# A change to a kernel

A Trainium2 kernel in raw Bass. Each change is traced through the code before it is run; then its result is given, and at the end why.

## The inputs

From the reference program:

~~~python
kernel_name = 'mk_early_fusion_d1_tok_img768_r4_c4f79b'
~~~

The reference program's inputs, by name, type and shape:

~~~text
x: float32 [4, 3, 96, 96]
txt: float32 [4, 512, 192]
L0_tok_curve: int32 [256, 2]
L0_tok_proj_w: float32 [192, 3]
L0_tok_proj_b: float32 [192]
L0_attn_Wq: float32 [192, 768]
L0_attn_Wk: float32 [192, 768]
L0_attn_Wv: float32 [192, 384]
L0_attn_Wg: float32 [192, 384]
L0_attn_Wo: float32 [384, 192]
L0_attn_gn_weight: float32 [384]
L0_attn_gn_bias: float32 [384]
L0_ffn_P: float32 [8, 192, 16]
L0_ffn_C: float32 [8, 64, 16]
L0_ffn_W1: float32 [8, 64, 16, 32]
L0_ffn_b1: float32 [8, 64, 32]
L0_ffn_W2: float32 [8, 64, 32, 16]
L0_ffn_b2: float32 [8, 64, 16]
L0_ffn_G1: float32 [128, 64]
L0_ffn_g1b: float32 [64]
L0_ffn_G2: float32 [64, 192]
L0_ffn_g2b: float32 [192]
~~~

## The kernel

This version passes the check below. Parts that the changes do not touch are left out, as marked.

~~~python
from contextlib import ExitStack
import concourse.bass as bass
from concourse import mybir
F32 = mybir.dt.float32
BF16 = mybir.dt.bfloat16
I32 = mybir.dt.int32
ALU = mybir.AluOpType
ACT = mybir.ActivationFunctionType
AXX = mybir.AxisListType.X
P = 128
B, CIN, IMG = 4, 3, 96
NPATCH, TXT, D = 256, 512, 192
D2 = D - P
T = NPATCH + TXT
CH = T // P
TILES = B * CH
PAIRS = TILES // 2
H, DQK, DV = 6, 128, 64
QK = H * DQK
HV = H * DV
VP = HV // P
S, R, M, TOPK, HID, GH = 8, 16, 64, 4, 32, 64
BLK = 512
# ... lines 24 to 29 stand in the diff
EPS = 1e-5
def ds(start, size):
    return bass.ds(start, size)
def fused_layer(nc, t):
    out = t["out"]
    w1_parts = nc.dram_tensor("w1_parts", (3, P, M * HID), BF16, kind="Internal").ap()
    b1_parts = nc.dram_tensor("b1_parts", (3, P, P), BF16, kind="Internal").ap()
    z_parts = nc.dram_tensor("z_parts", (3, P, B * T), BF16, kind="Internal").ap()
    w_parts = nc.dram_tensor("w_parts", (3, S * M, B * T), BF16, kind="Internal").ap()
    with ExitStack() as ctx:
        def alloc(stack, name, shape, dt=F32):
# ... lines 41 to 45 left out
        h = sb("h", [P, TILES + 2, D])
        ident = sb("ident", [P, P])
        stats = sb("stats", [P, TILES + 2, 6])
        mean = sb("mean", [P, TILES + 2])
        rstd = sb("rstd", [P, TILES + 2])
        gns = sb("gns", [P, TILES, VP, 6])
        lns = sb("lns", [P, 4, TILES + 2])
        with ExitStack() as region:
            oT = alloc(region, "oT", [P, TILES, VP, P])
            gate = alloc(region, "gate", [P, TILES, VP, P])
        with ExitStack() as region:
# ... lines 57 to 60 left out
            sc = alloc(region, "sc", [P, S, M + 4])
            mr = alloc(region, "mr", [P, S, M + 4])
            dist = alloc(region, "dist", [P, S * M + S * TOPK])
            taken = alloc(region, "taken", [P, S, M])
            wn = alloc(region, "wn", [P, S, M])
        gap = ctx.enter_context(nc.sbuf_tensor("region_one", [P, 2 * TILES * VP * P], F32))
        with ExitStack() as region:
            wcat = alloc(region, "wcat", [P, 2, 2 * QK + 2 * HV])
            rope = alloc(region, "rope", [P, CH, 4, P])
            oscale = alloc(region, "oscale", [P, CH, VP, P])
            vscale = alloc(region, "vscale", [P, CH, H])
# ... lines 72 to 92 left out
        w1st = sb("w1st", [P, S, M * HID], BF16)
# ... lines 94 to 97 left out
        cblk = sb("cblk", [P, S * M])
# ... lines 99 to 117 left out
        norm = sb("norm", [P, 2, S])
# ... lines 119 to 121 left out
        w1f = sb("w1f", [P, M * HID])
        w1p = sb("w1p", [P, 3, M * HID], BF16)
# ... lines 124 to 133 left out
        block = ctx.enter_context(nc.Block())
        names = ("ld_img ld_text ld_attn ld_late ld_w1 ld_scr st_w1 st_z zero hot seen picked_s pix_t pixt_s img image "
                 "st1 ln_var ln_std ln_done xn_d xn_t xn_e "
                 "q0 q1 k0 k1 v0 v1 g0 g1s rq0 rq1 rk0 rk1 ve0 ve1 ge0 ge1 aq0 aq1 ak0 ak1 tq0 tq1 tk0 tk1 "
                 "eq0 eq1 ek0 ek1 sc0 sc1 m0 m1 st0s st1s o0 o1 oe0 oe1 se0 se1 reset dchain "
                 "gn_in gn_m gn_dev gn_v gn_std gn_done yn yg_d wo_s res "
                 "x2_d x2_t x2_e z_s z_hi z_r z_mid z_lo b_hi b_r b_mid "
                 "a_full a_free w_full w_free w2_done y_done y_kept zc s_full s_copied t_top t_mr p_dist p_taken e_done "
# ... lines 142 to 150 stand in the diff
        def _(sp):
            sp.dma_start(curve_bc[:, :, :], _bcast(t["curve"], IMG)).then_inc(s["ld_img"], 16)
            sp.dma_start(curve_n[:, :, :], t["curve"].rearrange("(n p) c -> p n c", p=P)).then_inc(s["ld_img"], 16)
            sp.dma_start(iota_p[:, :], t["iota_p"]).then_inc(s["ld_img"], 16)
            sp.dma_start(iota_x[:, :], t["iota_x"]).then_inc(s["ld_img"], 16)
            sp.dma_start(xim.rearrange("p (n x) -> p n x", x=IMG),
                         t["x"].rearrange("b c y x -> y (b c) x")).then_inc(s["ld_img"], 16)
            sp.dma_start(wblk[:, :], t["wblk"]).then_inc(s["ld_img"], 16)
# ... lines 159 to 182 left out
            sp.wait_ge(s["st_w1"], 96)
            for n, k in enumerate((0, 1, 0, 2, 0, 1)):
                sp.dma_start(w1st[R * n:R * n + R, :, :],
                             w1_parts[k].rearrange("(s r) n -> r s n", r=R)).then_inc(s["ld_scr"], 16)
            for k in range(3):
                sp.dma_start(w1st[96 + k:97 + k, :, :],
                             b1_parts[k].rearrange("(o s a) n -> o s (a n)", o=1, s=S)).then_inc(s["ld_scr"], 16)
            with sp.Fori(0, NBLK) as i:
# ... lines 191 to 199 stand in the diff
            def load_stack(i, par, blk, a, kt):
                for n, k in enumerate((0, 0, 1, 0, 2, 1)):
                    sp.dma_start(zst[R * n:R * n + R, ds(par, 1), :, :].rearrange("p o j n -> p (o j) n"),
                                 z_parts[k, ds(a * (4 * R), 4 * R), ds(blk * BLK, BLK)]
                                 .rearrange("(j r) n -> r j n", r=R)).then_inc(s["stack"], 16)
                for k in range(3):
                    sp.dma_start(wst[32 * k:32 * k + 32, ds(par, 1), :, :].rearrange("p o j n -> p (o j) n"),
                                 _gate_rows(w_parts, k, a, kt, blk)).then_inc(s["stack"], 16)
            def load_w2(i, combo, half):
                sp.dma_start(w2cur[:, 4 * half:4 * half + 4, :, :].rearrange("p q j r -> p (q j r)"),
                             t["w2"][ds(combo, 1), :, 512 * half:512 * half + 512]
# ... lines 211 to 230 stand in the diff
                store_gates(i + LEAD)
            with sp.Fori(NIT - LEAD, NIT - 1) as i:
                step(i, gates=False)
            step(NIT - 1, last=True)
# ... lines 235 to 241 stand in the diff
                                     h[:, ds(blk * 4 + x, 3), :][:, 0:3:2, :]).then_inc(s["stored"], 16)
            sp.wait_ge(s["stored"], 16 * 2 * NBLK)
        @block.tensor
        def _(pe):
            pe.wait_ge(s["ld_img"], 16 * 7)
            pe.wait_ge(s["hot"], 1)
            for n in range(2):
                for k in range(3):
# ... lines 250 to 262 left out
            def xn_turn(n):
# ... lines 264 to 267 left out
                mm.then_inc(s["xn_t"], 1)
# ... lines 269 to 292 left out
            def heads(x, k, to_s):
# ... lines 294 to 296 left out
                mm.then_inc(s[f"sc{x}"], 1)
# ... lines 298 to 305 left out
                            o = bank(to, g * P, g * P + P, e * DV, e * DV + DV)
                            if part == 0:
                                mm = pe.matmul(o, vn[:, x, 2 * g + e, :], pT[:, x, 2 * g + e, :], start=True, stop=False)
                            else:
                                mm = pe.matmul(o, state[:, x, 2 * g + e, :], qkT[:, 2 * x, 2 * g + e, :],
                                               start=False, stop=True)
                mm.then_inc(s[f"o{x}"], 1)
            with pe.Fori(0, 2) as bb:
# ... lines 314 to 346 stand in the diff
                    heads(0, k, 4)
                    pe.wait_ge(s["eq1"], k + 1)
# ... lines 349 to 357 stand in the diff
            pe.matmul(bank(0, 0, 24), halves[:, :], gmv[:, :, :, :].rearrange("p b g k -> p (b g k)"),
                      start=True, stop=True).then_inc(s["gn_m"], 1)
            pe.wait_ge(s["gn_dev"], 1)
            pe.matmul(bank(1, 0, 12), halves[:, :], gtmp[:, 1, :, :].rearrange("p b g -> p (b g)"),
                      start=True, stop=True).then_inc(s["gn_v"], 1)
# ... lines 363 to 389 stand in the diff
                mm.then_inc(s["t_full"], 1)
            def gated_b2(tile):
                pe.wait_ge(s["wT_done"], tile + 1)
                pe.wait_ge(s["r_done"], tile + 1)
                for a in range(2):
                    for g in range(2):
                        mm = pe.matmul(bank(7, a * P, a * P + P), b2w[:, 2 * a + g, :], wT[:, 2 * a + g, :],
                                       start=(g == 0), stop=(g == 1))
                mm.then_inc(s["b2_full"], 1)
            pe.wait_ge(s["z_r"], NBLK + 1)
            with pe.Fori(0, LEAD) as i:
# ... lines 401 to 406 left out
            def second(n, i, u0, wait):
# ... lines 408 to 411 left out
                mm.then_inc(s["w2_done"], 1)
                return mm
            def iteration(i, prep):
                par = i % 2
                a = (i // 2) % 2
                base = a * (4 * M * HID) + par * (32 * HID)
# ... lines 418 to 421 left out
                for n in range(8):
                    for j in range(4):
                        u = 4 * n + j
                        pe.wait_ge(s["a_free"], UNITS * i + u + 1)
                        pe.matmul(bank(u % 4), w1flat[0:99, ds(base + j * (M * HID) + n * P, P)],
                                  zflat[0:99, ds(par * (4 * BLK) + j * BLK, BLK)],
                                  start=True, stop=True).then_inc(s["a_full"], 1)
                        pe.wait_ge(s["w_free"], UNITS * i + u + 1)
                        pe.matmul(bank(4 + u % 2), sel[:, n, :],
                                  wflat[0:96, ds(par * (4 * BLK) + j * BLK, BLK)],
                                  start=True, stop=True).then_inc(s["w_full"], 1)
                    if n == 0:
# ... lines 434 to 440 stand in the diff
                        second(n - 1, i, 4 * (n - 1), UNITS * i + 4 * n)
                    if prep and n == 1:
                        scores(i + LEAD)
                    if prep and n == 6:
                        turn_gates(i + LEAD)
                    if prep and n == 7:
                        gated_b2(i + LEAD)
            with pe.Fori(0, NIT - LEAD) as i:
                iteration(i, True)
            with pe.Fori(NIT - LEAD, NIT) as i:
                iteration(i, False)
            second(7, NIT, 28, UNITS * NIT)
            with pe.Fori(0, NBLK) as i:
                pe.wait_ge(s["fin_y"], i + 1)
                for a in range(2):
                    mm = pe.matmul(bank(0, 0, 512, 0, GH), g1[:, a, :], ysum[:, ds(i * 2 + a + 1, 1), :]
# ... lines 457 to 463 stand in the diff
        @block.scalar
        def _(act):
            act.wait_ge(s["pix_t"], 1)
            act.copy(pixT[:, :, :], bank(6, 0, 2 * P, 0, B * CIN + 1).rearrange("p (n t) -> p n t", n=2)).then_inc(s["pixt_s"], 1)
            act.wait_ge(s["img"], 1)
            for n in range(2):
                for k in range(2):
                    mm = act.copy(h[:, 12 * k + 2 * n:12 * k + 2 * n + 2, :],
                                  bank(2 * n + k, 0, 384).rearrange("p (b e) -> p b e", b=2))
            mm.then_inc(s["image"], 1)
# ... lines 474 to 480 stand in the diff
            xn_out(0)
            with act.Fori(0, 2) as bb:
                with act.Fori(0, CH) as c:
                    k = bb * CH + c
                    for x in range(2):
                        act.wait_ge(s["g0" if x == 0 else "g1s"], k + 1)
                        act.activation(gate[:, ds(k * 2 + x, 1), :, :].rearrange("p o g n -> p (o g n)"),
                                       bank(5 + 2 * x, 0, 384), ACT.Silu).then_inc(s[f"ge{x}"], 1)
                    xn_out(k + 1)
# ... lines 490 to 496 stand in the diff
            act.wait_ge(s["ld_w1"], 32)
            act.copy(w1p[:, 0, :], w1f[:, :])
            act.copy(b1p[:, 0, :], b1f[:, :]).then_inc(s["b_hi"], 1)
            act.wait_ge(s["b_r"], 1)
            act.copy(w1p[:, 1, :], w1f[:, :])
            act.copy(b1p[:, 1, :], b1f[:, :]).then_inc(s["b_mid"], 1)
            act.wait_ge(s["gn_std"], 1)
            act.activation(gtmp[:, 3, :, :], gtmp[:, 2, :, :], ACT.Sqrt).then_inc(s["gn_std"], 1)
            act.wait_ge(s["gn_done"], 1)
            with act.Fori(0, 2) as bb:
# ... lines 507 to 513 stand in the diff
                                                oT[:, ds(k * 2 + x, 1), g, :].rearrange("p o n -> p (o n)"),
                                                ACT.Identity,
                                                bias=gbias[:, :, :].rearrange("p b g -> p (b g)")[:, ds(col, 1)],
                                                scale=gscale[:, :, :].rearrange("p b g -> p (b g)")[:, ds(col, 1)])
                        mm.then_inc(s["yn"], 1)
# ... lines 519 to 550 stand in the diff
            with act.Fori(0, LEAD) as i:
                copy_scores(i)
                exps(i)
                high_part(i)
# ... lines 555 to 561 stand in the diff
                        act.activation(ring[:, u % 8, :], bank(u % 4), ACT.Gelu_apprx_tanh).then_inc(s["a_free"], 1)
                    if prep and n == 1:
                        copy_scores(i + LEAD)
                    if prep and n == 4:
                        exps(i + LEAD)
                    if prep and n == 6:
                        high_part(i + LEAD)
                    if prep and n == 7:
                        begin_sums(i + LEAD, (i + LEAD) // 4, ((i + LEAD) % 4) * P)
            act.wait_ge(s["ready"], 1)
            act.copy(act_carrier[:, :], ident[:, 0:1]).then_inc(s["a_free"], 4)
            with act.Fori(0, NIT - LEAD) as i:
                iteration(i, True)
            with act.Fori(NIT - LEAD, NIT) as i:
# ... lines 576 to 582 stand in the diff
        def _(dve):
            links = [0]
            def link(ins):
                links[0] += 1
                ins.then_inc(s["dchain"], 1)
                dve.wait_ge(s["dchain"], links[0])
            dve.memset(h[:, TILES:TILES + 2, :], 0.0)
            dve.memset(stats[:, TILES:TILES + 2, :], 0.0)
            link(dve.memset(pix[:, :, :], 1.0))
            dve.wait_ge(s["ld_img"], 16 * 7)
            dve.tensor_scalar(row_hot[:, :], curve_bc[:, :, 1], iota_p[0:IMG, 0:1], None, ALU.is_equal).then_inc(s["hot"], 1)
            link(dve.tensor_copy(curve_f[:, :, :], curve_n[:, :, :]))
            for n in range(2):
                ins = dve.tensor_scalar(col_hot[:, n, :], iota_x[:, :], curve_f[:, n, 0:1], None, ALU.is_equal)
            link(ins)
            dve.wait_ge(s["seen"], 1)
            for n in range(2):
                link(dve.tensor_tensor(picked.rearrange("p (k b x) -> p k b x", k=3, x=IMG),
                                       ps[:, 3 * n * 512:(3 * n + 3) * 512].rearrange("p (k f) -> p k f", k=3)[:, :, 0:384]
                                       .rearrange("p k (b x) -> p k b x", x=IMG),
                                       _mid2(col_hot[:, n, :], 3, 4), ALU.mult))
# ... lines 604 to 607 left out
            def moments(n, extra):
                st = stats[:, :, :]
                link(dve.tensor_tensor(lns[:, 0, :], st[:, :, 1], st[:, :, 4], ALU.add))
                link(dve.tensor_scalar(mean[:, :], lns[:, 0, :], 0.5, None, ALU.mult))
                link(dve.tensor_tensor(lns[:, 1, :], st[:, :, 1], st[:, :, 4], ALU.subtract))
                link(dve.tensor_tensor(lns[:, 0, :], lns[:, 1, :], lns[:, 1, :], ALU.mult))
                link(dve.tensor_tensor(lns[:, 1, :], st[:, :, 2], st[:, :, 5], ALU.add))
                link(dve.tensor_scalar(lns[:, 1, :], lns[:, 1, :], 1.0 / D, EPS, ALU.mult, ALU.add))
                dve.scalar_tensor_tensor(lns[:, 2, :], lns[:, 0, :], 0.25, lns[:, 1, :], ALU.mult,
                                         ALU.add).then_inc(s["ln_var"], 1)
                dve.wait_ge(s["ln_std"], n)
                link(dve.reciprocal(rstd[:, :], lns[:, 3, :]))
            dve.wait_ge(s["image"], 1)
            dve.wait_ge(s["ld_text"], 64)
            with dve.Fori(0, TILES) as i:
                dve.bn_stats(stats[:, ds(i, 1), :].rearrange("p o k -> p (o k)"),
                             h[:, ds(i, 1), :].rearrange("p o e -> p (o e)")).then_inc(s["st1"], 1)
# ... lines 625 to 631 stand in the diff
                                            ALU.subtract, ALU.mult)
                ins.then_inc(s["xn_d"], 1)
            xn_make(0)
            dve.wait_ge(s["ld_attn"], 16 * 6)
            def table(c, n, a, b):
                v = rope[:, ds(c, 1), n, a:b].rearrange("p o d -> p (o d)")
                return _mid(v, H)
            def rotate(x, kind, k, c):
                what = "qk"[kind]
# ... lines 641 to 648 stand in the diff
                dve.tensor_tensor(t2[:, n, :, 0:hd], src[:, :, hd:], table(c, 2 * kind + 1, 0, hd), ALU.mult)
                dve.tensor_tensor(t2[:, n, :, hd:], src[:, :, 0:hd], table(c, 2 * kind + 1, hd, DQK),
                                  ALU.mult).then_inc(s[f"r{what}{x}"], 1)
            def values(x, k, c):
                dve.wait_ge(s[f"v{x}"], k + 1)
                dve.tensor_tensor(vn[:, x, :, :], bank(4 + 2 * x, 0, HV).rearrange("p (h v) -> p h v", v=DV),
# ... lines 655 to 663 stand in the diff
                    rotate(0, 0, k, c)
                    rotate(0, 1, k, c)
                    values(0, k, c)
                    rotate(1, 0, k, c)
                    rotate(1, 1, k, c)
                    values(1, k, c)
                    xn_make(k + 1)
                    for x in range(2):
                        dve.wait_ge(s[f"sc{x}"], k + 1)
                        to = 4 + 2 * x
                        dve.tensor_tensor(pT[:, x, :, :], ps[:, to * 512:to * 512 + QK].rearrange("p (h n) -> p h n", n=P),
# ... lines 675 to 690 stand in the diff
                    ins.then_inc(s["st1"], 1)
            dve.wait_ge(s["st1"], TILES + PAIRS)
            attention_over(dve)
            for b in range(B):
                first = 12 * (b // 2) + b % 2
                for g in range(VP):
                    ins = dve.bn_aggr(gmv[:, b, g, :], gns[:, first:first + 11:2, g, :])
            ins.then_inc(s["gn_in"], 1)
            dve.wait_ge(s["b_hi"], 1)
            dve.tensor_tensor(w1f[:, :], w1f[:, :], w1p[:, 0, :], ALU.subtract)
            dve.tensor_tensor(b1f[:, :], b1f[:, :], b1p[:, 0, :], ALU.subtract).then_inc(s["b_r"], 1)
            dve.wait_ge(s["gn_m"], 1)
            m1 = bank(0, 0, 24).rearrange("p (b g k) -> p b g k", b=B, g=VP)
            link(dve.tensor_tensor(gtmp[:, 0, :, :], gmv[:, :, :, 0], m1[:, :, :, 0], ALU.subtract))
            dve.tensor_tensor(gtmp[:, 1, :, :], gtmp[:, 0, :, :], gtmp[:, 0, :, :], ALU.mult).then_inc(s["gn_dev"], 1)
            link(dve.tensor_scalar(gtmp[:, 4, :, :], m1[:, :, :, 1], EPS, None, ALU.add))
            link(dve.tensor_copy(gtmp[:, 5, :, :], m1[:, :, :, 0]))
# ... lines 708 to 711 left out
            dve.tensor_tensor(w1p[:, 2, :], w1f[:, :], w1p[:, 1, :], ALU.subtract)
            dve.tensor_tensor(b1p[:, 2, :], b1f[:, :], b1p[:, 1, :], ALU.subtract).then_inc(s["z_lo"], 1)
# ... lines 714 to 716 left out
            link(dve.tensor_tensor(gscale[:, :, :], gtmp[:, 0, :, :], _mid(gnw[:, :], B), ALU.mult))
            link(dve.tensor_tensor(gtmp[:, 4, :, :], gtmp[:, 5, :, :], gscale[:, :, :], ALU.mult))
            dve.tensor_tensor(gbias[:, :, :], _mid(gnb[:, :], B), gtmp[:, 4, :, :], ALU.subtract).then_inc(s["gn_done"], 1)
            with dve.Fori(0, PAIRS) as k:
                for x in range(2):
                    dve.wait_ge(s["yn"], k * 2 + x + 1)
                    v = yg[:, x, :, :].rearrange("p g n -> p (g n)")
                    dve.tensor_tensor(v, v, gate[:, ds(k * 2 + x, 1), :, :].rearrange("p o g n -> p (o g n)"),
# ... lines 725 to 733 stand in the diff
            moments(2, 0)
            dve.wait_ge(s["yg_d"], TILES)
            dve.memset(ring[:, :, :], 0.0)
            dve.memset(ysum[:, :, :], 0.0)
            dve.memset(zst[:, :, :, :], 0.0)
            dve.memset(wst[:, :, :, :], 0.0)
            dve.memset(w2cur[:, :, :, :], 0.0)
            dve.memset(uT[:, :], 1.0)
            link(dve.memset(norm[:, :, :], 0.0))
# ... lines 743 to 749 stand in the diff
                                            ALU.subtract, ALU.mult)
                ins.then_inc(s["x2_d"], 1)
                dve.wait_ge(s["z_hi"], i + 1)
                dve.tensor_tensor(zr[:, :], bank(6), zp[:, 0, :], ALU.subtract).then_inc(s["z_r"], 1)
                dve.wait_ge(s["z_mid"], i + 1)
# ... lines 755 to 768 stand in the diff
                ins.then_inc(s["t_top"], 1)
                dve.wait_ge(s["t_top"], tile * 3 + 1)
                dve.tensor_copy(top4[:, :, :], top8[:, :, 0:TOPK]).then_inc(s["t_top"], 1)
                dve.wait_ge(s["t_top"], tile * 3 + 2)
                dve.memset(top8[:, :, TOPK:8], FILLER).then_inc(s["t_top"], 1)
                dve.wait_ge(s["t_top"], tile * 3 + 3)
                carry_waits()
                for g in range(S):
                    ins = dve.match_replace(mr[:, g, :], top8[:, g, :], sc[:, g, :], TAKEN)
# ... lines 778 to 791 stand in the diff
            dve.memset(carrier[:, :], 0.0).then_inc(s["ready"], 1)
            dve.wait_ge(s["ready"], 1)
            with dve.Fori(0, LEAD) as i:
                place_z(i)
                search(i)
# ... lines 797 to 805 stand in the diff
                for n in range(8):
# ... lines 807 to 813 stand in the diff
                        if prep:
                            place_z(i + LEAD)
                        keep_sums(i, ds((i + 1) // 2, 1), i + LEAD - 1 if prep else TILES)
                    if prep and n == 2:
                        search(i + LEAD)
                    if prep and n == 5:
                        normaliser(i + LEAD)
                    if prep and n == 6:
                        remainder(i + LEAD)
            dve.memset(carrier[:, :], 0.0).then_inc(s["w_free"], 2)
            with dve.Fori(0, NIT - LEAD) as i:
                iteration(i, True)
# ... lines 826 to 840 stand in the diff
                        n = 2 * x + kind
                        pool.wait_ge(s[f"r{what}{x}"], k + 1)
                        pool.tensor_tensor(t1[:, n, :, :].rearrange("p h d -> p (h d)"),
                                           t1[:, n, :, :].rearrange("p h d -> p (h d)"),
# ... lines 845 to 852 stand in the diff
                                   _last(top4[:, :, 0], M), ALU.subtract)
# ... lines 854 to 868 stand in the diff
                pool.tensor_copy(wp[:, 1, :, :], wr[:, :, :]).then_inc(s["mid_done"], 1)
                pool.wait_ge(s["mid_done"], tile + 1)
                pool.tensor_tensor(wp[:, 2, :, :], wr[:, :, :], wp[:, 1, :, :], ALU.subtract).then_inc(s["lo_done"], 1)
            pool.wait_ge(s["ready"], 1)
            with pool.Fori(0, TILES) as i:
                gates(i)
def _mid(v, n):
    return v.rearrange("p (o d) -> p o d", o=1).to_broadcast([v.shape[0], n, v.shape[1]])
# ... lines 877 to 882 left out
def _gate_rows(w_parts, k, a, kt, blk):
    v = w_parts[k, :, ds(blk * BLK, BLK)].rearrange("(a j e m) n -> a e m j n", a=2, j=4, e=2)
    return v[ds(a, 1), ds(kt, 1)].rearrange("a e m j n -> (a e m) j n")
def constants():
# ... lines 887 to 898 left out
    rope = np.stack(tabs, 1).reshape(CH, P, 4, P).transpose(1, 0, 2, 3)
# ... lines 900 to 902 left out
    osc = np.repeat(osc.reshape(VP, 2, 1, T), DV, 2).reshape(VP, P, CH, P).transpose(1, 2, 0, 3)
    vsc = (gamma[None, :] ** -pos[:, None]).reshape(CH, P, H).transpose(1, 0, 2)
# ... lines 905 to 913 left out
def layouts(i):
# ... lines 915 to 921 left out
    cblk = np.zeros((S, R, S, M), f)
# ... lines 923 to 926 left out
    b2 = np.zeros((2, M, 4, 4, 32), f)
# ... lines 928 to 931 left out
    return {
# ... lines 933 to 936 left out
        "pw": g["L0_ffn_P"].transpose(1, 0, 2).reshape(D, S * R), "cblk": cblk.reshape(P, S * M),
        "w1": g["L0_ffn_W1"].transpose(0, 2, 1, 3).reshape(P, M * HID), "b1": g["L0_ffn_b1"].reshape(P, P),
# ... lines 939 to 955 left out
~~~

## The check

Each version is built for the chip and then run in the instruction-level simulator with its race detector on. The run must end, and the outputs must be finite and agree with the reference within bounds. A version can fail by a data race, a semaphore race, a deadlock, NaN or inf, wrong values, a read of memory that it has not written, or a refusal by the build. The simulator fills memory that was never written with NaN and refuses most reads of bytes that still belong to an earlier tile.

## Change 1, to the kernel above

~~~diff
--- before.py
+++ after.py
@@ -24,6 +24,7 @@
 NBLK = B * T // BLK
 NIT = NBLK * 4
 LEAD = 5
+LENT = 1
 UNITS = 32
 TAKEN = -3.0e38
 FILLER = -2.9e38
@@ -142,9 +143,11 @@
                  "n_done p_em p_w t_full hi_done r_done mid_done lo_done w_stored stack w2_lo w2_hi wT_done b2_full y_begun "
                  "ready fin_y fin_u fin_g fin_o fin_h stored").split()
         s = {n: sem(n) for n in names}
+        lent = ("oe0 se0 oe1 se1 m0 m1 o0 o1 aq0 aq1 ak0 ak1 x2_e x2_t z_s res wo_s y_begun "
+                "t_mr p_dist p_taken b2_full w_stored st_z fin_o fin_h s_full p_w lo_done t_full p_em n_done w2_done y_kept w_full xn_t").split()
         def attention_over(eng):
             for n in ("oe0", "oe1", "se0", "se1", "ge0", "ge1", "xn_e"):
-                eng.wait_ge(s[n], PAIRS + (n == "xn_e"))
+                eng.wait_ge(s[n], PAIRS + (n == "xn_e") + LENT * (n in lent))
         def settle(eng):
             eng.wait_ge(s["ready"], 1)
         @block.sync
@@ -191,9 +194,9 @@
                 sp.wait_ge(s["z_lo"], i + 2)
                 sp.dma_start(z_parts[:, :, ds(i * BLK, BLK)].rearrange("k p n -> p k n"),
                              zp[:, :, :]).then_inc(s["st_z"], 16)
-            sp.wait_ge(s["st_z"], 16 * NBLK)
+            sp.wait_ge(s["st_z"], LENT + 16 * NBLK)
             def store_gates(tile):
-                sp.wait_ge(s["lo_done"], tile + 1)
+                sp.wait_ge(s["lo_done"], LENT + tile + 1)
                 for k in range(3):
                     sp.dma_start(w_parts[k, :, ds(tile * P, P)].rearrange("(g p) n -> p g n", p=P),
                                  wp[:, k, :, :]).then_inc(s["w_stored"], 16)
@@ -211,20 +214,20 @@
                              .rearrange("o p n -> (o p) n")).then_inc(s["w2_hi" if half else "w2_lo"], 16)
             with sp.Fori(0, LEAD) as i:
                 store_gates(i)
-            sp.wait_ge(s["w_stored"], 48 * LEAD)
+            sp.wait_ge(s["w_stored"], LENT + 48 * LEAD)
             sp.wait_ge(s["ready"], 1)
             load_stack(0, 0, 0, 0, 0)
             load_w2(0, 0, 0)
             def step(i, last=False, gates=True):
-                sp.wait_ge(s["w2_done"], 8 * i + 1)
+                sp.wait_ge(s["w2_done"], LENT + 8 * i + 1)
                 load_w2(i, i % 4, 1)
                 if not last:
-                    sp.wait_ge(s["w_full"], UNITS * i)
+                    sp.wait_ge(s["w_full"], LENT + UNITS * i)
                     sp.wait_ge(s["stack"], 144 * (i + 1))
-                    sp.wait_ge(s["w_stored"], 48 * (i + LEAD) if gates else 48 * TILES)
+                    sp.wait_ge(s["w_stored"], LENT + 48 * (i + LEAD) if gates else 48 * TILES)
                     n = i + 1
                     load_stack(n, n % 2, n // 4, (n // 2) % 2, n % 2)
-                    sp.wait_ge(s["w2_done"], 8 * i + 5)
+                    sp.wait_ge(s["w2_done"], LENT + 8 * i + 5)
                     load_w2(n, n % 4, 0)
             with sp.Fori(0, NIT - LEAD) as i:
                 step(i)
@@ -235,7 +238,7 @@
             with sp.Fori(0, 2) as bb:
                 with sp.Fori(0, 3) as cb:
                     blk = bb * 3 + cb
-                    sp.wait_ge(s["fin_h"], blk + 1)
+                    sp.wait_ge(s["fin_h"], LENT + blk + 1)
                     for x in range(2):
                         sp.dma_start(out[ds(bb * 2 + x, 1), ds(cb * 2 * P, 2 * P), :]
                                      .rearrange("o (k p) e -> p (o k) e", p=P),
@@ -314,33 +317,33 @@
                 with pe.Fori(0, CH) as c:
                     k = bb * CH + c
                     pe.wait_ge(s["xn_e"], k + 1)
-                    pe.wait_ge(s["oe0"], k)
-                    pe.wait_ge(s["se0"], k)
+                    pe.wait_ge(s["oe0"], LENT + k)
+                    pe.wait_ge(s["se0"], LENT + k)
                     wide(0, 0, 0, QK, "q0")
-                    pe.wait_ge(s["oe1"], k)
-                    pe.wait_ge(s["se1"], k)
+                    pe.wait_ge(s["oe1"], LENT + k)
+                    pe.wait_ge(s["se1"], LENT + k)
                     wide(2, 0, QK, QK, "k0")
-                    pe.wait_ge(s["m0"], k)
+                    pe.wait_ge(s["m0"], LENT + k)
                     values_gates(4, 0)
                     pe.wait_ge(s["rq0"], k + 1)
                     wide(0, 1, 0, QK, "q1")
                     pe.wait_ge(s["rk0"], k + 1)
                     wide(2, 1, QK, QK, "k1")
-                    pe.wait_ge(s["m1"], k)
+                    pe.wait_ge(s["m1"], LENT + k)
                     values_gates(6, 1)
                     pe.wait_ge(s["ve0"], k + 1)
                     xn_turn(k + 1)
                     pe.wait_ge(s["ve1"], k + 1)
                     pe.wait_ge(s["ge1"], k + 1)
-                    pe.wait_ge(s["ak0"], k + 1)
+                    pe.wait_ge(s["ak0"], LENT + k + 1)
                     turn(6, t1[:, 1], "tk0")
-                    pe.wait_ge(s["aq1"], k + 1)
+                    pe.wait_ge(s["aq1"], LENT + k + 1)
                     turn(0, t1[:, 2], "tq1")
                     pe.wait_ge(s["xn_e"], k + 2)
                     pe.wait_ge(s["ge0"], k + 1)
-                    pe.wait_ge(s["aq0"], k + 1)
+                    pe.wait_ge(s["aq0"], LENT + k + 1)
                     turn(4, t1[:, 0], "tq0")
-                    pe.wait_ge(s["ak1"], k + 1)
+                    pe.wait_ge(s["ak1"], LENT + k + 1)
                     turn(2, t1[:, 3], "tk1")
                     pe.wait_ge(s["eq0"], k + 1)
                     pe.wait_ge(s["ek0"], k + 1)
@@ -349,9 +352,9 @@
                     pe.wait_ge(s["ek1"], k + 1)
                     heads(1, k, 6)
                     pe.wait_ge(s["reset"], bb + 1)
-                    pe.wait_ge(s["m0"], k + 1)
+                    pe.wait_ge(s["m0"], LENT + k + 1)
                     outputs(0, 0)
-                    pe.wait_ge(s["m1"], k + 1)
+                    pe.wait_ge(s["m1"], LENT + k + 1)
                     outputs(1, 2)
             pe.wait_ge(s["ld_late"], 16 * 12)
             pe.wait_ge(s["gn_in"], 1)
@@ -363,27 +366,27 @@
             with pe.Fori(0, PAIRS) as k:
                 for x in range(2):
                     pe.wait_ge(s["yg_d"], k * 2 + x + 1)
-                    pe.wait_ge(s["res"], k * 2)
+                    pe.wait_ge(s["res"], LENT + k * 2)
                     for g in range(VP):
                         mm = pe.matmul(bank(2 + x, 0, D), yg[:, x, g, :], wo[:, g, :], start=(g == 0), stop=(g == VP - 1))
                     mm.then_inc(s["wo_s"], 1)
             with pe.Fori(0, NBLK) as i:
                 pe.wait_ge(s["x2_d"], i + 1)
-                pe.wait_ge(s["x2_e"], i)
+                pe.wait_ge(s["x2_e"], LENT + i)
                 for n in range(4):
                     pe.transpose(bank(4, n * P, n * P + P), x2[:, n, 0:P], ident[:, :])
                     mm = pe.transpose(bank(5, n * P, n * P + P, 0, D2), x2[:, n, P:D], ident[:, :])
                 mm.then_inc(s["x2_t"], 1)
-                pe.wait_ge(s["x2_e"], i + 1)
+                pe.wait_ge(s["x2_e"], LENT + i + 1)
                 pe.wait_ge(s["z_r"], i + 1)
                 pe.matmul(bank(6), pw[:, 0, :], x2T[:, 0, :], start=True, stop=False)
                 pe.matmul(bank(6), pw[0:D2, 1, :], x2T[0:D2, 1, :], start=False, stop=True).then_inc(s["z_s"], 1)
             def scores(tile):
-                pe.wait_ge(s["y_begun"], tile)
+                pe.wait_ge(s["y_begun"], LENT + tile)
                 pe.wait_ge(s["zc"], tile + 1)
                 pe.matmul(bank(7), zcur[:, :], cblk[:, :], start=True, stop=True).then_inc(s["s_full"], 1)
             def turn_gates(tile):
-                pe.wait_ge(s["p_w"], tile + 1)
+                pe.wait_ge(s["p_w"], LENT + tile + 1)
                 for g in range(4):
                     mm = pe.transpose(bank(7, g * P, g * P + P),
                                       wn[:, 2 * g:2 * g + 2, :].rearrange("p s m -> p (s m)"), ident[:, :])
@@ -434,7 +437,7 @@
                         second(7, i, 28, UNITS * i)
                     else:
                         if n == 1:
-                            pe.wait_ge(s["y_kept"], i + 1)
+                            pe.wait_ge(s["y_kept"], LENT + i + 1)
                             pe.wait_ge(s["w2_lo"], 16 * (i + 1))
                         if n == 5:
                             pe.wait_ge(s["w2_hi"], 16 * (i + 1))
@@ -457,7 +460,7 @@
                                    .rearrange("p o n -> p (o n)"), start=(a == 0), stop=(a == 1))
                 mm.then_inc(s["fin_u"], 1)
                 pe.wait_ge(s["fin_g"], i + 1)
-                pe.wait_ge(s["fin_h"], i)
+                pe.wait_ge(s["fin_h"], LENT + i)
                 for n in range(4):
                     mm = pe.matmul(bank(1 + n, 0, D), uT[:, n * P:n * P + P], g2[:, :], start=True, stop=True)
                 mm.then_inc(s["fin_o"], 1)
@@ -474,7 +477,7 @@
             act.wait_ge(s["ln_var"], 1)
             act.activation(lns[:, 3, :], lns[:, 2, :], ACT.Sqrt).then_inc(s["ln_std"], 1)
             def xn_out(n):
-                act.wait_ge(s["xn_t"], n + 1)
+                act.wait_ge(s["xn_t"], LENT + n + 1)
                 act.copy(xnT[:, :, 0, :], bank(4, 0, 2 * P).rearrange("p (x n) -> p x n", x=2))
                 act.copy(xnT[0:D2, :, 1, :], bank(4, 2 * P, 4 * P, 0, D2)
                          .rearrange("p (x n) -> p x n", x=2)).then_inc(s["xn_e"], 1)
@@ -490,7 +493,7 @@
                     for x, kind in ((0, 1), (1, 0), (0, 0), (1, 1)):
                         what = "qk"[kind]
                         act.wait_ge(s[f"t{what}{x}"], k + 1)
-                        act.wait_ge(s[f"o{x}"], k)
+                        act.wait_ge(s[f"o{x}"], LENT + k)
                         to = (0 if x else 4) + 2 * kind
                         act.copy(qkT[:, 2 * x + kind, :, :].rearrange("p h n -> p (h n)"),
                                  ps[:, to * 512:to * 512 + QK]).then_inc(s[f"e{what}{x}"], 1)
@@ -507,7 +510,7 @@
                 with act.Fori(0, CH) as c:
                     k = bb * CH + c
                     for x in range(2):
-                        act.wait_ge(s["wo_s"], k * 2)
+                        act.wait_ge(s["wo_s"], LENT + k * 2)
                         for g in range(VP):
                             col = (bb * 2 + x) * VP + g
                             mm = act.activation(yg[:, x, g, :],
@@ -519,32 +522,32 @@
             act.wait_ge(s["ln_var"], 2)
             act.activation(lns[:, 3, :], lns[:, 2, :], ACT.Sqrt).then_inc(s["ln_std"], 1)
             with act.Fori(0, NBLK) as i:
-                act.wait_ge(s["x2_t"], i + 1)
-                act.wait_ge(s["z_s"], i)
+                act.wait_ge(s["x2_t"], LENT + i + 1)
+                act.wait_ge(s["z_s"], LENT + i)
                 act.copy(x2T[:, 0, :], bank(4))
                 act.copy(x2T[0:D2, 1, :], bank(5, 0, 512, 0, D2)).then_inc(s["x2_e"], 1)
-                act.wait_ge(s["z_s"], i + 1)
-                act.wait_ge(s["st_z"], 16 * i)
+                act.wait_ge(s["z_s"], LENT + i + 1)
+                act.wait_ge(s["st_z"], LENT + 16 * i)
                 act.copy(zT[:, ds(i * BLK, BLK)], bank(6))
                 act.copy(zp[:, 0, :], bank(6)).then_inc(s["z_hi"], 1)
                 act.wait_ge(s["z_r"], i + 2)
                 act.copy(zp[:, 1, :], zr[:, :]).then_inc(s["z_mid"], 1)
             def copy_scores(tile):
-                act.wait_ge(s["s_full"], tile + 1)
-                act.wait_ge(s["t_mr"], tile)
-                act.wait_ge(s["p_dist"], tile)
+                act.wait_ge(s["s_full"], LENT + tile + 1)
+                act.wait_ge(s["t_mr"], LENT + tile)
+                act.wait_ge(s["p_dist"], LENT + tile)
                 act.copy(sc[:, :, 0:M], bank(7).rearrange("p (s m) -> p s m", m=M)).then_inc(s["s_copied"], 1)
             def exps(tile):
-                act.wait_ge(s["p_dist"], tile + 1)
+                act.wait_ge(s["p_dist"], LENT + tile + 1)
                 act.activation(dist[:, :], dist[:, :], ACT.Exp).then_inc(s["e_done"], 1)
             def high_part(tile):
-                act.wait_ge(s["t_full"], tile + 1)
-                act.wait_ge(s["w_stored"], 48 * tile)
+                act.wait_ge(s["t_full"], LENT + tile + 1)
+                act.wait_ge(s["w_stored"], LENT + 48 * tile)
                 act.copy(wp[:, 0, :, :].rearrange("p g n -> p (g n)"), bank(7)).then_inc(s["hi_done"], 1)
-                act.wait_ge(s["b2_full"], tile)
+                act.wait_ge(s["b2_full"], LENT + tile)
                 act.copy(wT[:, :, :].rearrange("p g n -> p (g n)"), bank(7)).then_inc(s["wT_done"], 1)
             def begin_sums(tile, blk, col):
-                act.wait_ge(s["b2_full"], tile + 1)
+                act.wait_ge(s["b2_full"], LENT + tile + 1)
                 act.copy(ysum[:, ds(blk * 2 + 1, 2), ds(col, P)],
                          bank(7, 0, 2 * P).rearrange("p (a n) -> p a n", a=2)).then_inc(s["y_begun"], 1)
             act.wait_ge(s["ready"], 1)
@@ -555,7 +558,7 @@
                 begin_sums(i, i // 4, (i % 4) * P)
             def iteration(i, prep):
                 for n in range(8):
-                    act.wait_ge(s["w2_done"], 8 * i + n)
+                    act.wait_ge(s["w2_done"], LENT + 8 * i + n)
                     for j in range(4):
                         u = 4 * n + j
                         act.wait_ge(s["a_full"], UNITS * i + u + 1)
@@ -576,7 +579,7 @@
                 iteration(i, False)
             with act.Fori(0, NBLK) as i:
                 act.wait_ge(s["fin_u"], i + 1)
-                act.wait_ge(s["fin_o"], i)
+                act.wait_ge(s["fin_o"], LENT + i)
                 act.activation(uT[0:GH, :], bank(0, 0, 512, 0, GH), ACT.Gelu_apprx_tanh,
                                bias=g1b[:, :]).then_inc(s["fin_g"], 1)
         @block.vector
@@ -625,7 +628,7 @@
             dve.wait_ge(s["st1"], TILES)
             moments(1, 0)
             def xn_make(n):
-                dve.wait_ge(s["xn_t"], n)
+                dve.wait_ge(s["xn_t"], LENT + n)
                 for x in range(2):
                     ins = dve.tensor_scalar(xn[:, x, :], h[:, ds(n * 2 + x, 1), :].rearrange("p o e -> p (o e)"),
                                             mean[:, ds(n * 2 + x, 1)], rstd[:, ds(n * 2 + x, 1)],
@@ -641,8 +644,8 @@
                 to = 2 * kind
                 src = ps[:, to * 512:to * 512 + QK].rearrange("p (h d) -> p h d", d=DQK)
                 dve.wait_ge(s[f"{what}{x}"], k + 1)
-                dve.wait_ge(s[f"a{what}{x}"], k)
-                dve.wait_ge(s[f"o{x}"], k)
+                dve.wait_ge(s[f"a{what}{x}"], LENT + k)
+                dve.wait_ge(s[f"o{x}"], LENT + k)
                 n = 2 * x + kind
                 hd = DQK // 2
                 dve.tensor_tensor(t1[:, n, :, :], src, table(c, 2 * kind, 0, DQK), ALU.mult)
@@ -655,9 +658,9 @@
                                   _last(vscale[:, ds(c, 1), :].rearrange("p o h -> p (o h)"), DV),
                                   ALU.mult).then_inc(s[f"ve{x}"], 1)
             with dve.Fori(0, 2) as bb:
-                dve.wait_ge(s["o0"], bb * CH)
-                dve.wait_ge(s["o1"], bb * CH)
-                dve.wait_ge(s["se1"], bb * CH)
+                dve.wait_ge(s["o0"], LENT + bb * CH)
+                dve.wait_ge(s["o1"], LENT + bb * CH)
+                dve.wait_ge(s["se1"], LENT + bb * CH)
                 dve.memset(state[:, :, :, :], 0.0).then_inc(s["reset"], 1)
                 with dve.Fori(0, CH) as c:
                     k = bb * CH + c
@@ -675,16 +678,16 @@
                                           _mid(causal[:, :], H), ALU.mult).then_inc(s[f"m{x}"], 1)
                     dve.wait_ge(s["reset"], bb + 1)
                     for x in range(2):
-                        dve.wait_ge(s[f"o{x}"], k + 1)
+                        dve.wait_ge(s[f"o{x}"], LENT + k + 1)
                         dve.tensor_tensor(oT[:, ds(k * 2 + x, 1), :, :].rearrange("p o g n -> p (o g n)"),
                                           bank(2 * x, 0, HV),
                                           oscale[:, ds(c, 1), :, :].rearrange("p o g n -> p (o g n)"),
                                           ALU.mult).then_inc(s[f"oe{x}"], 1)
-                        dve.wait_ge(s[f"se{x}"], k)
+                        dve.wait_ge(s[f"se{x}"], LENT + k)
                         sx = state[:, x, :, :].rearrange("p h v -> p (h v)")
                         dve.tensor_tensor(sx, bank(2 * x + 1, 0, HV), sx, ALU.add).then_inc(s[f"se{x}"], 1)
                     for x in range(2):
-                        dve.wait_ge(s[f"oe{x}"], k + 1)
+                        dve.wait_ge(s[f"oe{x}"], LENT + k + 1)
                         for g in range(VP):
                             ins = dve.bn_stats(gns[:, ds(k * 2 + x, 1), g, :].rearrange("p o k -> p (o k)"),
                                                oT[:, ds(k * 2 + x, 1), g, :].rearrange("p o n -> p (o n)"))
@@ -725,9 +728,9 @@
                                       ALU.mult).then_inc(s["yg_d"], 1)
                 for x in range(2):
                     hx = h[:, ds(k * 2 + x, 1), :].rearrange("p o e -> p (o e)")
-                    dve.wait_ge(s["wo_s"], k * 2 + x + 1)
+                    dve.wait_ge(s["wo_s"], LENT + k * 2 + x + 1)
                     dve.tensor_tensor(hx, bank(2 + x, 0, D), hx, ALU.add).then_inc(s["res"], 1)
-                    dve.wait_ge(s["res"], k * 2 + x + 1)
+                    dve.wait_ge(s["res"], LENT + k * 2 + x + 1)
                     dve.bn_stats(stats[:, ds(k * 2 + x, 1), :].rearrange("p o k -> p (o k)"), hx).then_inc(s["st1"], 1)
             dve.wait_ge(s["st1"], TILES + PAIRS + TILES)
             dve.wait_ge(s["dchain"], links[0])
@@ -743,7 +746,7 @@
             link(dve.memset(zst[96:99, :, :, :], 1.0))
             dve.memset(sc[:, :, M:M + 4], FILLER).then_inc(s["z_r"], 1)
             with dve.Fori(0, NBLK) as i:
-                dve.wait_ge(s["x2_t"], i)
+                dve.wait_ge(s["x2_t"], LENT + i)
                 for n in range(4):
                     ins = dve.tensor_scalar(x2[:, n, :], h[:, ds(i * 4 + n, 1), :].rearrange("p o e -> p (o e)"),
                                             mean[:, ds(i * 4 + n, 1)], rstd[:, ds(i * 4 + n, 1)],
@@ -755,14 +758,14 @@
                 dve.wait_ge(s["z_r"], i + 2)
                 dve.tensor_tensor(zp[:, 2, :], zr[:, :], zp[:, 1, :], ALU.subtract).then_inc(s["z_lo"], 1)
             def place_z(tile):
-                dve.wait_ge(s["s_full"], tile)
+                dve.wait_ge(s["s_full"], LENT + tile)
                 dve.tensor_copy(zcur[:, :], zT[:, ds(tile * P, P)]).then_inc(s["zc"], 1)
             def carry_waits():
                 dve.memset(carrier[:, :], 0.0)
             def search(tile):
                 dve.wait_ge(s["s_copied"], tile + 1)
-                dve.wait_ge(s["p_dist"], tile)
-                dve.wait_ge(s["p_taken"], tile)
+                dve.wait_ge(s["p_dist"], LENT + tile)
+                dve.wait_ge(s["p_taken"], LENT + tile)
                 carry_waits()
                 for g in range(S):
                     ins = dve.max(top8[:, g, :], sc[:, g, 0:M])
@@ -778,14 +781,14 @@
                 ins.then_inc(s["t_mr"], 1)
             def normaliser(tile):
                 dve.wait_ge(s["e_done"], tile + 1)
-                dve.wait_ge(s["p_w"], tile)
+                dve.wait_ge(s["p_w"], LENT + tile)
                 dve.tensor_reduce(norm[:, 0, :], dist[:, S * M:].rearrange("p (s k) -> p s k", k=TOPK), AXX,
                                   ALU.add).then_inc(s["n_done"], 1)
-                dve.wait_ge(s["n_done"], tile * 2 + 1)
+                dve.wait_ge(s["n_done"], LENT + tile * 2 + 1)
                 dve.reciprocal(norm[:, 1, :], norm[:, 0, :]).then_inc(s["n_done"], 1)
             def remainder(tile):
                 dve.wait_ge(s["wT_done"], tile + 1)
-                dve.wait_ge(s["lo_done"], tile)
+                dve.wait_ge(s["lo_done"], LENT + tile)
                 dve.tensor_tensor(wr[:, :, :].rearrange("p g n -> p (g n)"), bank(7),
                                   wp[:, 0, :, :].rearrange("p g n -> p (g n)"), ALU.subtract).then_inc(s["r_done"], 1)
             dve.wait_ge(s["z_r"], NBLK + 1)
@@ -797,9 +800,9 @@
                 normaliser(i)
                 remainder(i)
             def keep_sums(i, slot, begun):
-                dve.wait_ge(s["w2_done"], 8 * i + 1)
-                dve.wait_ge(s["y_kept"], i)
-                dve.wait_ge(s["y_begun"], begun)
+                dve.wait_ge(s["w2_done"], LENT + 8 * i + 1)
+                dve.wait_ge(s["y_kept"], LENT + i)
+                dve.wait_ge(s["y_begun"], LENT + begun)
                 v = ysum[:, slot, :].rearrange("p o n -> p (o n)")
                 dve.tensor_tensor(v, bank(6), v, ALU.add).then_inc(s["y_kept"], 1)
             def iteration(i, prep):
@@ -807,7 +810,7 @@
                     for j in range(4):
                         u = 4 * n + j
                         dve.wait_ge(s["a_free"], UNITS * i + u + 1 + 4)
-                        dve.wait_ge(s["w_full"], UNITS * i + u + 1)
+                        dve.wait_ge(s["w_full"], LENT + UNITS * i + u + 1)
                         dve.tensor_tensor(ring[:, u % 8, :], bank(4 + u % 2), ring[:, u % 8, :],
                                           ALU.mult).then_inc(s["w_free"], 1)
                     if n == 0:
@@ -826,15 +829,17 @@
             with dve.Fori(NIT - LEAD, NIT) as i:
                 iteration(i, False)
             keep_sums(NIT, slice(12, 13), TILES)
-            dve.wait_ge(s["y_kept"], NIT + 1)
+            dve.wait_ge(s["y_kept"], LENT + NIT + 1)
             dve.memset(carrier[:, :], 0.0).then_inc(s["fin_y"], NBLK)
             with dve.Fori(0, NBLK) as i:
-                dve.wait_ge(s["fin_o"], i + 1)
+                dve.wait_ge(s["fin_o"], LENT + i + 1)
                 v = h[:, ds(i * 4, 4), :]
                 src = ps[:, 512:5 * 512].rearrange("p (n f) -> p n f", n=4)[:, :, 0:D]
                 dve.tensor_tensor(v, src, v, ALU.add).then_inc(s["fin_h"], 1)
         @block.gpsimd
         def _(pool):
+            for n in lent:
+                pool.nop().then_inc(s[n], LENT)
             with pool.Fori(0, PAIRS) as k:
                 for x in range(2):
                     for kind, what in enumerate("qk"):
@@ -845,8 +850,8 @@
                                            t2[:, n, :, :].rearrange("p h d -> p (h d)"),
                                            ALU.add).then_inc(s[f"a{what}{x}"], 1)
             def gates(tile):
-                pool.wait_ge(s["p_em"], tile)
-                pool.wait_ge(s["n_done"], tile * 2)
+                pool.wait_ge(s["p_em"], LENT + tile)
+                pool.wait_ge(s["n_done"], LENT + tile * 2)
                 pool.wait_ge(s["t_top"], tile * 3 + 3)
                 pool.wait_ge(s["s_copied"], tile + 1)
                 pool.tensor_tensor(dist[:, 0:S * M].rearrange("p (s m) -> p s m", m=M), sc[:, :, 0:M],
@@ -854,15 +859,15 @@
                 pool.tensor_tensor(dist[:, S * M:].rearrange("p (s k) -> p s k", k=TOPK), top4[:, :, :],
                                    _last(top4[:, :, 0], TOPK), ALU.subtract).then_inc(s["p_dist"], 1)
                 settle(pool)
-                pool.wait_ge(s["t_mr"], tile + 1)
+                pool.wait_ge(s["t_mr"], LENT + tile + 1)
                 pool.tensor_scalar(taken[:, :, :], mr[:, :, 0:M], TAKEN, None, ALU.is_equal).then_inc(s["p_taken"], 1)
-                pool.wait_ge(s["p_taken"], tile + 1)
+                pool.wait_ge(s["p_taken"], LENT + tile + 1)
                 pool.wait_ge(s["e_done"], tile + 1)
-                pool.wait_ge(s["t_full"], tile)
+                pool.wait_ge(s["t_full"], LENT + tile)
                 pool.tensor_tensor(taken[:, :, :], dist[:, 0:S * M].rearrange("p (s m) -> p s m", m=M),
                                    taken[:, :, :], ALU.mult).then_inc(s["p_em"], 1)
-                pool.wait_ge(s["p_em"], tile + 1)
-                pool.wait_ge(s["n_done"], tile * 2 + 2)
+                pool.wait_ge(s["p_em"], LENT + tile + 1)
+                pool.wait_ge(s["n_done"], LENT + tile * 2 + 2)
                 pool.tensor_tensor(wn[:, :, :], taken[:, :, :], _last(norm[:, 1, :], M), ALU.mult).then_inc(s["p_w"], 1)
                 settle(pool)
                 pool.wait_ge(s["r_done"], tile + 1)
~~~

### Trace

1. Hunks in order.
 - `LENT = 1` is new. `lent` names 36 semaphores. `attention_over` adds LENT for names in the list.
 - sync: waits on `st_z`, `lo_done`, `w_stored`, `w2_done`, `w_full` and `fin_h` are raised. One of them sits in a conditional expression.
 - tensor: waits on `oe`, `se`, `m`, `aq`/`ak`, `res`, `x2_e`, `y_begun`, `p_w`, `y_kept` and `fin_h` are raised.
 - scalar: `xn_t`, `o`, `wo_s`, `x2_t`, `z_s`, `st_z`, `s_full`, `t_mr`, `p_dist`, `t_full`, `w_stored`, `b2_full`, `w2_done`, `fin_o`.
 - vector: `xn_t`, `a*`, `o`, `se1`, `se`, `oe`, `wo_s`, `res`, `x2_t`, `s_full`, `p_dist`, `p_taken`, `p_w`, `n_done`, `lo_done`, `w2_done`, `y_kept`, `y_begun`, `w_full`, `fin_o`.
 - gpsimd: a Python loop issues one `pool.nop().then_inc(s[n], LENT)` per name at the start; waits on `p_em`, `n_done`, `t_mr`, `p_taken` and `t_full` are raised. No buffer, bank or shape changes.

2. Names and start. Every entry of `lent` appears in `names`, so `s[n]` resolves, and none is listed twice. The nops precede every wait on gpsimd, so nothing can hold them back. The Trainium skill's PSUM page warns that a nop's increment says nothing about earlier engine work. Here no earlier gpsimd engine work exists, and the nop is not asked to prove any.

3. Can a raised wait pass too early? For a wait at 1+m, at most one unit comes from the nop, so at least m real increments have arrived. With k=0, `pe.wait_ge(s["oe0"], 1)` needs the nop. With k=5, it needs nop + 5. At `attention_over`, 12+1 needs all 12. Protection is unchanged wherever LENT is added.

4. Can a wait at 1 be met by a real increment in place of the nop, giving a semaphore race? Early semaphores first.
 - `xn_t`: `xn_make(0)` waits for 1 before it raises `xn_d`; the tensor turn of that data comes later.
 - `oe0`, `se0`, `oe1`, `se1`, `m0`, `m1`: tensor waits for 1 before the matmuls whose results vector reads before its increments.
 - `o0`/`o1`: vector waits for 1 before `reset`; tensor waits for `reset` before `outputs`.
 - `aq`/`ak`: raised by gpsimd itself, after the nops.
 The real increments are therefore downstream of the nop.

5. Middle phase.
 - `wo_s`: scalar waits for 1 before `yn`, which leads to `yg_d` and then the matmul.
 - `res`: tensor waits for 1 before the matmul that vector adds.
 - `x2_t`: vector waits for 1 before `x2_d`.
 - `x2_e`: tensor waits for 1 before `x2_t`.
 - `z_s`: scalar waits for 1 before `x2_e`, which the z matmul needs.
 - `st_z`: scalar waits for 1 before `z_hi`; the store needs `z_lo`, later in that chain.
 Each closes by dependency, not by timing.

6. Late phase. `s_full` is waited for at 1 in `place_z(0)` before `zc`, which the score matmul needs. `t_mr` and `p_dist` are waited for at 1 before `s_copied`. `b2_full` and `w_stored` are waited for at 1 in `high_part(0)`. Does `w2_done` differ? Tensor raises it in iteration 0 at n=0, where scalar waits for it at 1. That tensor work follows `turn_gates`, which waits for `p_w` at 2, raised by a gpsimd instruction after all the nops. So the nop increment is already ordered. The same chain covers `w_full`, `y_kept`, `y_begun`, `fin_o` and `fin_h`.

7. Self-waits. `n_done`: nop makes 1; `tensor_reduce` makes 2, met by `LENT + tile * 2 + 1` = 2; reciprocal makes 3, met by gpsimd's `LENT + 2`. Tile 23 gives 48 and 49. `p_em` and `p_taken`: 1, then 2 at tile 0. `y_kept`: starts at 1, `keep_sums(0)` waits 1 and raises 2, tensor waits `LENT + 0 + 1` = 2; last `LENT + NIT + 1` = 26 is 1 + 25 calls. `fin_h`: 7 at the end, and sync's last wait is `1 + 5 + 1` = 7. No hang appears.

8. The conditional: `LENT + 48 * (i + LEAD) if gates else 48 * TILES`. Python groups the sum in the true arm only, so the false arm is 48*24 = 1152 with no LENT. It is used for i = 19..22; 23 has `last=True`. The total is 1 + 1152 = 1153. Does this wait admit an early load of `w_parts` block 5, whose last columns are tile 23?

9. Values: tiles 0 to 22 give 1 + 1104 = 1105. The three stores of tile 23 give 1121, 1137 and 1153 if each completion adds 16 at once. With any one store missing the value is 1137, below 1152, so all three are needed. The Trainium skill's DMA page says each participating engine adds 1 separately, so on silicon 1152 can be seen with one engine's share outstanding. That is a true weakness. Whether the simulator splits the 16 is not shown. If it adds 16 as a unit, no data race and no ambiguous wait result, since the nop's unit is ordered long before.

10. Time around that gap: tile 23's store is issued after `step(18)`. Step 19 then waits for `w2_done` at 1+153 and `w_full` at 1+608, which is most of an iteration. The values would be right in practice; only an ordering check could object.

11. Mixed increments on `st_z` and `w_stored`. The DMA page asks for a dedicated semaphore that is 0 at first DMA use; here it is 1. The counts still work: `st_z` ends at 97 and sync waits `1 + 96` = 97; `w_stored` waits 1 + 240 after LEAD tiles. A refusal for this would have to come from a check that no printed line shows.

12. Waits in left-out lines: the helpers `wide`, `values_gates`, `outputs`, `xn_turn`, `scores` prologue order and `second` are partly unseen. A left-out wait on a lent name would lack the +1. No printed line shows such a wait, so no fault rests on it.

13. Weighing: the scheme is consistent, with one missing LENT in the false arm of step 8. The riskiest access is the load of block 5 from `w_parts`; with 16-unit completions, `48 * TILES` = 1152 exceeds 1137 and closes it. Ranked doubts are a race over that wait, then a missed wait in hidden lines, then a rule on DMA semaphores. A pass is the likelier forecast.

Verdict before the run: it passes the check (chance of passing: 66 in 100).

### Result

The version failed with a semaphore race.

~~~text
SemaphoreRace: SP (I-3679) waits for semaphore $209 w_stored >= 1152, which can be met part-way through SP (I-316) (incremented it to 1121), SP (I-321) (incremented it to 1137), SP (I-326) (incremented it to 1153): on hardware the wait may pass before all of it has landed.
~~~

## Trying a fix

Steps 8 and 9 found it: the false arm of the `w_stored` wait in `step` stays at 1152, while the three SP stores named end at 1121, 1137 and 1153. It needs `LENT` in both arms; no other printed wait on a lent name lacks it.

~~~diff
--- before.py
+++ after.py
@@ -225,5 +225,5 @@
                     sp.wait_ge(s["w_full"], LENT + UNITS * i)
                     sp.wait_ge(s["stack"], 144 * (i + 1))
-                    sp.wait_ge(s["w_stored"], LENT + 48 * (i + LEAD) if gates else 48 * TILES)
+                    sp.wait_ge(s["w_stored"], LENT + (48 * (i + LEAD) if gates else 48 * TILES))
                     n = i + 1
                     load_stack(n, n % 2, n // 4, (n // 2) % 2, n % 2)
~~~

With the parentheses the false arm waits for 1153, which is the nop's 1 plus 48 * 24, so every unit of the last three stores must land. The true arm keeps its value. The total reaches 1153 exactly, so no deadlock arises. What remains is a second fault hidden behind the first, such as a missed wait in lines not printed or in the closing phase; the printed waits show none. Chance of passing: 90 in 100.

The patched version passed the check.

The run confirms that a wait for the full 1153 removes the race; the patched version was not run on a chip. The parentheses cure the fault and give up nothing of the change: the nop and every other raised wait stay, and the true arm keeps its value. The printed lines show no other place to mend. The forecast's open risk, a second fault behind the first, did not show.

## Why change 1 failed

The rule, from the Trainium skill's DMA page, is that only the full increment means that all data landed. A threshold strictly inside the last increment of 16 can be met with 15 of its units present. Before the change, `48 * TILES` was the exact total of all the stores.

On a chip the failing version loses the guarantee: `load_stack` for the last block could read `w_parts` before one engine's share of tile 23 landed. How likely that is has not been shown: none of the other counts that step 19 waits for needs those stores to land; not run.

The trace in hindsight. Steps 8 and 9 found the line, its values and the one-engine gap. Step 9 then called it "a true weakness" but closed it with "If it adds 16 as a unit, no data race and no ambiguous wait result". That assumed the checker treats a DMA increment as atomic. Yet the check lists a semaphore race as a failure of its own. Step 13 repeated the closure: "1152 exceeds 1137 and closes it".

Step 10's "only an ordering check could object" passed over the fact that the check includes one. Its thresholds, 1 + 153 for `w2_done` and 1 + 608 for `w_full`, are right, but "most of an iteration" is not. Tile 23's stores wait for `lo_done`, which needs `turn_gates(23)` at n = 6 of iteration 18, while those two counts are reached by n = 0 of iteration 19. Neither waits for the stores, so "The values would be right in practice" was not established. Step 11's doubt about a nonzero start drew no complaint; the patched version keeps that start and passes.

To carry over. When a constant offset is added to a semaphore that DMAs raise by 16, evaluate every arm of every wait on it, with Python's precedence, and require each threshold to equal the offset plus whole DMA increments; a threshold inside an increment that nothing else orders before the wait is a race, even when it exceeds the previous total.
